# A change to a kernel

A Trainium2 kernel in raw Bass. Each change is traced through the code before it is run; then its result is given, and at the end why.

## The inputs

From the reference program:

~~~python
kernel_name = 'mk_adj_resnorm_d4_adj_r2_8dc669'
~~~

The reference program's inputs, by name, type and shape:

~~~text
x: float32 [32, 256, 256]
adj: float32 [32, 256, 256]
nodemask: bool [32, 256]
L0_gnn_W: float32 [256, 512]
L1_gnn_W1: float32 [256, 256]
L1_gnn_b1: float32 [256]
L1_gnn_W2: float32 [256, 256]
L1_gnn_b2: float32 [256]
L1_gnn_W3: float32 [256, 256]
L1_gnn_b3: float32 [256]
L2_gnn_W_qkv: float32 [256, 1536]
L2_gnn_W_out: float32 [512, 256]
L2_gnn_b_out: float32 [256]
L3_gnn_W_qk: float32 [128, 256]
L3_gnn_W_v: float32 [256, 256]
~~~

## The kernel

This version passes the check below. Parts that the changes do not touch are left out, as marked.

~~~python
from contextlib import ExitStack
import numpy as np
import concourse.bass as bass
from concourse import mybir
F32 = mybir.dt.float32
F32R = mybir.dt.float32r
ALU = mybir.AluOpType
ACT = mybir.ActivationFunctionType
AX = mybir.AxisListType
def graph_blocks_kernel(nc, x_d, adj_d, nodemask, xT_d, adjT_d, w0_d, w123_d, L1_b1, L1_b2, L1_b3, wqkv_d, wout_d,
                        L2_bout, w3_d, out):
    G, N, F = out.shape
    P = 128
    NT = N // P
    FT = F // P
    D = 64
    HEADS = wout_d.shape[0] * wout_d.shape[1] // D
    PAIRS = HEADS // 2
    INNER = HEADS * D
    LN_EPS, DEG_EPS = 1e-5, 1e-6
    MIX = 0.33
    ADJS = 4
    QK_SCALE = D ** -0.5
    BIG = 2.0 ** 100
    L3C = 2 * D + F
    HALF = 16
    assert (N, F, PAIRS, G % 2) == (256, 256, 4, 0)
    out_d = out.rearrange("g (n p) f -> g p n f", p=P)
    ctx = ExitStack()
    with ctx:
        def sb(name, shape, dt=F32):
            return ctx.enter_context(nc.sbuf_tensor(name, shape, dt))
        def sem(name):
            return ctx.enter_context(nc.semaphore(name))
        def sems(name, n=2):
            return [sem(f"{name}_{i}") for i in range(n)]
        w123_raw = sb("w123_raw", [P, 3, FT, F])
        work = sb("work", [P, 2, 2 * NT * 2 * N])
        wqkv_raw = work[:, :, 0:3 * INNER]
        b1_col = sb("b1_col", [P, FT])
        b2_col = sb("b2_col", [P, FT])
        b3_row = sb("b3_row", [P, F])
        bout_row = sb("bout_row", [P, F])
        ident = sb("ident", [P, P])
        one = sb("one", [1, 1])
        minus_half = sb("minus_half", [P, NT])
        eps = sb("eps", [P, NT])
        w0 = [sb(f"w0_{s}", [P, FT, 2 * F], F32R) for s in "hl"]
        w123 = [sb(f"w123_{s}", [P, 3, FT, F], F32R) for s in "hl"]
        wqkv = [sb(f"wqkv_{s}", [P, FT, 3, INNER], F32R) for s in "hl"]
        wout = [sb(f"wout_{s}", [P, PAIRS, F], F32R) for s in "hl"]
        w3 = [sb(f"w3_{s}", [P, FT, L3C], F32R) for s in "hl"]
# ... lines 53 to 68 left out
        adjT = [sb(f"adjT_{s}", [P, ADJS, NT, N], F32R) for s in "hl"]
        sb("space_1", [P, HALF])
        fT = [sb(f"fT_{s}", [P, FT, N], F32R) for s in "hl"]
        sup = [sb(f"sup_{s}", [P, NT, F], F32R) for s in "hl"]
# ... lines 73 to 75 left out
        x1_b3 = sb("x1_b3", [P, NT, F])
        hid = sb("hid", [P, FT, N])
        hidT = [sb(f"hidT_{s}", [P, FT, N], F32R) for s in "hl"]
        x2_pre = sb("x2_pre", [P, NT, F])
        x2 = sb("x2", [P, NT, F])
        x2_bout = sb("x2_bout", [P, 2, NT, F])
        x2T = [sb(f"x2T_{s}", [P, FT, N], F32R) for s in "hl"]
        v_sb = sb("v_sb", [P, NT, INNER])
        w0_raw = v_sb
        qkT = [sb(f"qkT_{s}", [P, 2, 2, N + HALF], F32R)[:, :, :, 0:N] for s in "hl"]
        prob = work[:, 0].rearrange("p (a i h j) -> p a i h j", a=2, i=NT, h=2)
        shift = sb("shift", [P, 2, 2, NT])
        psum_exp = sb("psum_exp", [P, 2, 2, NT])
        rsum = sb("rsum", [P, 2, 2, NT])
        probT = work[:, 1].rearrange("p (a h j i) -> p a h j i", a=2, h=2, j=NT)
        sb("space_2", [P, HALF // 2])
        oT = [sb(f"oT_{s}", [P, PAIRS, N], F32R) for s in "hl"]
        x3_pre = sb("x3_pre", [P, NT, F])
        x3 = sb("x3", [P, NT, F])
        x3T = [sb(f"x3T_{s}", [P, FT, N], F32R) for s in "hl"]
        qkv3 = sb("qkv3", [P, NT, L3C])
        w3_raw = qkv3
# ... lines 98 to 106 left out
        gate_col = sb("gate_col", [P, NT])
        x4_pre = sb("x4_pre", [P, NT, F])
        y_sb = sb("y_sb", [P, 2, NT, F])
        wout_raw = y_sb.rearrange("p b t f -> p (b t) f")
        early_sup, early_hidT = ([o[:, 2 * i:2 * i + 2] for o in oT] for i in range(2))
        def fT_of(g):
            return x3T if g == 1 else fT
        def sup_of(g):
            return early_sup if g == 1 else sup
        def hid_of(g):
            return x3_pre if g == 1 else hid
        def hidT_of(g):
            return early_hidT if g == 1 else hidT
        bn = sb("bn", [P, 4, NT, 6])
        mv = sb("mv", [P, 4, NT, 2])
        rstd = sb("rstd", [P, 4, NT])
        minus_mean = sb("minus_mean", [P, 2, NT])
        centre = sb("centre", [P, 2, NT])
        psum = ctx.enter_context(nc.psum_tensor("psum", [P, 8, 512], F32))
        SUP0 = 0
        SELF = 2
        AGG = 3
        GCN = 5
        X2T = 3
        VALUES = 6
        Y = 4
        X3T = 4
        PROJ3 = 0
        ADJK = 4
        GATE_ROW = 5
        GATE_COL = 5
        SUP = (5, 4, 1)
        HID = (1, 5)
        QK = (3, 6, 1, 0)
        SCORES = (2, 6, 4, 0)
        PROBT = ((6, 1), (7, 6), (2, 3), (5, 0))
        PV = (6, 7, 1, 0)
        MASK = 0
        def bank(n):
            return psum[:, n]
        def bank2(n):
            return psum[:, n:n + 2]
        def psum_row():
            return bank(GATE_ROW)[0:1, 0:N].rearrange("a (t p) -> a p t", t=NT)
        def halves(ap):
            return ap.rearrange("p (a b) -> p a b", a=2)
        dma_w0, dma_w123 = sems("dma_w0"), sems("dma_w123", 3)
# ... lines 154 to 187 left out
        def once(g):
            return min(g + 1, G)
        def nth(g, p):
            return min(PAIRS * g + p + 1, PAIRS * G)
        def nth2(g, p, i):
            return min(2 * (PAIRS * g + p) + i + 1, 2 * PAIRS * G)
        def live(g):
            return 0 <= g < G
        def loaded(g):
            return 16 * (g // 2 + 1)
        def x3_done(eng, g):
            if g < ACT_X3:
                reuse(eng, act_x3, once(g))
            else:
                eng.wait_ge(dve_x[2], g - ACT_X3 + 1)
        def y_done(eng, g):
            if g < ACT_Y:
                reuse(eng, act_y, once(g))
            else:
                eng.wait_ge(dve_y, g - ACT_Y + 1)
        def reuse(eng, semaphore, n):
            if n > 0:
                eng.wait_ge(semaphore, n)
        W0, W1, W2, W3TH, W_QKV, W_OUT, W_LAST = 1, 3, 4, 5, 6, 8, 9
        BIAS_DMAS = 4
        FIRST, LAST = 5, G + 1
        DMA_GATE = G - 3
# ... lines 215 to 217 left out
        def _(sp):
            def fetch(dst, src, g, semaphore):
                sp.dma_start(dst[:, g % 2], src[bass.ds(g, 1)].rearrange("g p n f -> (g p) n f")) \
                    .then_inc(semaphore[g % 2], 16)
            def load_x(g):
                fetch(xT_sb, xT_d, g, dma_xT)
            def load_adjT(g):
                fetch(adjT_sb, adjT_d, g, dma_adjT)
            def load_adj(g):
                fetch(adj_sb, adj_d, g, dma_adj)
            def load_nodes(g):
                fetch(x_sb, x_d, g, dma_x)
                sp.dma_start(mask_row[:, g % 2], nodemask[bass.ds(g, 1)].broadcast_to([P, N])) \
                    .then_inc(dma_mask_row[g % 2], 16)
            def load_rest(g):
                load_adjT(g)
                load_adj(g)
                load_nodes(g)
# ... lines 236 to 245 left out
            def turn_gate(g):
                sp.wait_ge(dve_gate, once(g))
                reuse(sp, act_gate_exp, once(g - 1))
                sp.dma_start(gate_row[:, :, :], minus_gate[:, :]).then_inc(dma_gate_row, 16)
            def turn_gate_probs(g):
                sp.wait_ge(dve_gate_prob, once(g))
                reuse(sp, dve_x4_pre, once(g - 1))
                sp.dma_start(gate_col[:, :], gate_prob[:, :, :]).then_inc(dma_gate_col, 16)
            def store(g):
                b = g % 2
                y_done(sp, g)
                sp.dma_start(out_d[bass.ds(g, 1)].rearrange("g p n f -> (g p) n f"), y_sb[:, b]) \
                    .then_inc(dma_out[b], 16)
            sp.dma_start(mask_all_u8[:, :], nodemask).then_inc(dma_mask, 16)
            load_x(0)
            def load_w0(half):
                sp.dma_start(w0_raw[:, :, (1 - half) * F:(2 - half) * F], w0_d[half]).then_inc(dma_w0[half], 16)
            def load_w123(i):
                sp.dma_start(w123_raw[:, i], w123_d[i]).then_inc(dma_w123[i], 16)
            load_w0(0)
            load_w0(1)
            load_adjT(0)
            load_x(1)
            load_adj(0)
            load_w123(0)
            load_nodes(0)
            load_adjT(1)
            load_w123(1)
# ... lines 274 to 283 left out
            load_nodes(1)
            sp.dma_start(wqkv_raw[:, :, :], wqkv_d).then_inc(dma_wqkv, 16)
            sp.dma_start(wout_raw[:, :, :], wout_d).then_inc(dma_wout, 16)
            sp.dma_start(w3_raw[:, :, :], w3_d).then_inc(dma_w3, 16)
            for k in range(2, G + 6):
                if 0 <= k - 5 < DMA_GATE:
# ... lines 290 to 296 left out
            for b in range(2):
                sp.wait_ge(dma_out[b], 16 * (G // 2))
        @block.gpsimd
        def _(pool):
# ... lines 301 to 324 left out
            def slot(s):
                norm_rstd(3, s - 4)
                norm_rstd(1, s)
                norm_rstd(2, s - 2)
                norm_rstd(0, s + 1)
# ... lines 330 to 345 left out
            def last_graphs():
                norm_rstd(3, G - 3)
                norm_rstd(2, G - 1)
                norm_rstd(3, G - 2)
                norm_rstd(3, G - 1)
# ... lines 351 to 355 left out
        def _(act):
            def copy(dst, src, scale=1.0):
                return nc.scalar.activation(dst, src, ACT.Copy, scale=scale)
            def weight_hi(dst, src):
                return copy(dst, src).then_inc(act_w, 1)
            def w0_hi(half):
                act.wait_ge(dma_w0[half], 16)
                cols = slice((1 - half) * F, (2 - half) * F)
                weight_hi(w0[0][:, :, cols], w0_raw[:, :, cols])
            def w123_hi(i):
                act.wait_ge(dma_w123[i], 16)
                weight_hi(w123[0][:, i], w123_raw[:, i])
            def wqkv_hi(k):
                act.wait_ge(dma_wqkv, 16)
                weight_hi(wqkv[0][:, k].rearrange("p i (h d) -> p i h d", d=D),
                          wqkv_raw[:, k].rearrange("p (h i d) -> p i h d", i=3, d=D))
            def wout_hi():
                act.wait_ge(dma_wout, 16)
                weight_hi(wout[0][:, :, :], wout_raw[:, :, :])
            def w3_hi():
                act.wait_ge(dma_w3, 16)
                weight_hi(w3[0][:, :, :], w3_raw[:, :, :])
            def masks():
                act.wait_ge(dma_mask, 16)
                copy(mask_all[:, :], mask_all_u8[:, :]).then_inc(act_mask_fp, 1)
                act.wait_ge(pe_mask, 1)
                copy(mask_col[:, :, :], bank(MASK)[:, 0:NT * G].rearrange("p (t g) -> p t g", t=NT))
                copy(big_col[:, :, :], bank(MASK)[:, 0:NT * G].rearrange("p (t g) -> p t g", t=NT), scale=BIG) \
                    .then_inc(act_mask, 1)
            def x_hi(g):
                if not live(g):
                    return
                act.wait_ge(dma_xT[g % 2], loaded(g))
                copy(fT_of(g)[0][:, :, :], xT_sb[:, g % 2]).then_inc(act_xT, 1)
            def adj_hi(g):
                if not live(g):
                    return
                act.wait_ge(dma_adjT[g % 2], loaded(g))
                copy(adjT[0][:, g % ADJS], adjT_sb[:, g % 2]).then_inc(act_adjT, 1)
            def degrees(g):
                if not live(g):
                    return
                act.wait_ge(dma_adj[g % 2], loaded(g))
                reuse(act, dve_rdeg, once(g - 1))
                for t in range(NT):
                    last = nc.scalar.activation(adj_junk[:, t], adj_sb[:, g % 2, t], ACT.Copy,
                                                accum_out=deg[:, t:t + 1])
                last.then_inc(act_deg, 1)
            def adj_exp(g):
                if not live(g):
                    return
                act.wait_ge(dma_adj[g % 2], loaded(g))
                reuse(act, dve_extra, once(g - 1))
                nc.scalar.activation(exp_adj[:, :, :], adj_sb[:, g % 2], ACT.Exp, scale=-1.0) \
                    .then_inc(act_exp_adj, 1)
            def mask_bias(g):
                if not live(g):
                    return
                act.wait_ge(dma_mask_row[g % 2], loaded(g))
                if g == 0:
                    act.wait_ge(act_mask, 1)
                for t in range(NT):
                    last = nc.scalar.activation(minus_big[:, g % 2, t], mask_row[:, g % 2], ACT.Copy,
                                                bias=-BIG, scale=big_col[:, t, g:g + 1])
                last.then_inc(act_minus_big, 1)
            def sup0_hi(g):
                if not live(g):
                    return
                if g == 1:
                    act.wait_ge(pe_sup0, once(g))
                elif g == 2:
                    act.wait_ge(pe_sup0, once(g))
                else:
                    reuse(act, pe_gcn, once(g - 1))
                    act.wait_ge(pe_sup0, once(g))
                copy(sup_of(g)[0][:, :, :], halves(bank(SUP0))).then_inc(act_sup0, 1)
            def self_copy(g):
                if not live(g):
                    return
                act.wait_ge(pe_self, once(g))
                reuse(act, dve_agg, once(g - 1))
                copy(self_part[:, :, :], halves(bank(SELF))).then_inc(act_self, 1)
            def x1_hi(g):
                if not live(g):
                    return
                act.wait_ge(dve_x[0], once(g))
                copy(fT_of(g)[0][:, :, :], x1[:, :, :]).then_inc(act_x1_hi, 1)
            def sup_hi(layer, g):
                if not live(g):
                    return
                act.wait_ge(pe_sup[layer], once(g))
                copy(sup_of(g)[0][:, :, :], halves(bank(SUP[layer]))).then_inc(act_sup[layer], 1)
            def hidden(layer, g):
                if not live(g):
# ... lines 450 to 457 left out
            def hidden_hi(layer, g):
                if not live(g):
                    return
                act.wait_ge(act_hid[layer], once(g))
                copy(hidT_of(g)[0][:, :, :], hid_of(g)[:, :, :]).then_inc(act_hid_hi[layer], 1)
            def x2_hi(g):
                if not live(g):
                    return
                act.wait_ge(pe_x2T, once(g))
                copy(x2T[0][:, :, :], halves(bank(X2T))).then_inc(act_x2T, 1)
            def values(g):
                if not live(g):
                    return
                act.wait_ge(pe_v, once(g))
                copy(v_sb[:, :, :], bank2(VALUES), scale=MIX).then_inc(act_v, 1)
            def qk_hi(g, p):
                if not live(g):
                    return
                act.wait_ge(pe_qk, nth(g, p))
                if p == 2:
                    act.wait_ge(pe_scores, nth(g, p - 2))
                copy(qkT[0][:, p % 2], halves(bank(QK[p]))).then_inc(act_qk, 1)
            def exps(g, p, i):
                if not live(g):
                    return
                act.wait_ge(dve_scores, nth2(g, p, i))
                for h in range(2):
                    last = nc.scalar.activation(prob[:, p % 2, i, h], prob[:, p % 2, i, h], ACT.Exp,
                                                bias=shift[:, p % 2, h, i:i + 1], scale=-1.0,
                                                accum_out=psum_exp[:, p % 2, h, i:i + 1])
                last.then_inc(act_exp, 1)
            def probs_t(g, p, h):
                if not live(g):
                    return
                act.wait_ge(pe_probT, nth2(g, p, h))
                copy(probT[:, p % 2, h], halves(bank(PROBT[p][h]))).then_inc(act_probT, 1)
            def out_hi(g, p):
                if not live(g):
                    return
                act.wait_ge(pe_pv, nth(g, p))
                copy(oT[0][:, p], bank(PV[p])[:, 0:N]).then_inc(act_oT, 1)
            def x3_hi(g):
                if not live(g):
                    return
                act.wait_ge(pe_x3T, once(g))
                copy(x3T[0][:, :, :], halves(bank(X3T))).then_inc(act_x3T, 1)
            def tail_qkv(g):
                if not live(g):
                    return
                act.wait_ge(pe_proj3, once(g))
                copy(qkv3[:, :, :], bank2(PROJ3)[:, :, 0:L3C]).then_inc(act_qkv3, 1)
            def gate_exps(g):
                if not live(g):
                    return
                act.wait_ge(dve_gate_shift, once(g))
                row = gate_row if g < DMA_GATE else psum_row()
                nc.scalar.activation(gate_exp[:, :, :], row[:, :, :], ACT.Exp, bias=gate_shift[:, :],
                                     scale=-1.0, accum_out=gate_sum[:, :]).then_inc(act_gate_exp, 1)
            def gate_column(g):
                if g < DMA_GATE:
                    return
                act.wait_ge(pe_gate_col, g - DMA_GATE + 1)
                copy(gate_col[:, :], bank(GATE_COL)[:, 0:NT]).then_inc(act_gate_col, 1)
            def norm_apply(k, g):
                if not live(g) or g >= (ACT_X3 if k == 2 else ACT_Y):
                    return
                act.wait_ge(pool_centre[k - 2], once(g))
                if k == 2:
                    reuse(act, dve_x4_pre, once(g - 1))
                if k == 3:
                    reuse(act, dma_out[g % 2], 16 * (g // 2))
                src, dst = ((x3_pre, x3), (x4_pre, y_sb[:, g % 2]))[k - 2]
                for t in range(NT):
                    last = nc.scalar.activation(dst[:, t], src[:, t], ACT.Identity,
                                                bias=centre[:, k - 2, t:t + 1], scale=rstd[:, k, t:t + 1])
                last.then_inc(act_y if k == 3 else act_x3, 1)
            def slot(s):
                probs_t(s - 3, 2, 0)
# ... lines 536 to 544 left out
                out_hi(s - 3, 3)
                sup_hi(1, s - 1)
                exps(s - 2, 0, 1)
                qk_hi(s - 2, 2)
                gate_exps(s - 4)
                exps(s - 2, 1, 0)
                hidden(1, s - 1)
                hidden_hi(1, s - 1)
                adj_exp(s)
                exps(s - 2, 1, 1)
                mask_bias(s - 1)
                adj_hi(s)
                norm_apply(3, s - 5)
                sup_hi(2, s - 1)
                sup0_hi(s)
                values(s - 2)
                self_copy(s)
                qk_hi(s - 2, 3)
                probs_t(s - 2, 0, 0)
                probs_t(s - 2, 0, 1)
                probs_t(s - 2, 1, 0)
                probs_t(s - 2, 1, 1)
                x2_hi(s - 1)
                norm_apply(2, s - 3)
                exps(s - 2, 2, 0)
                exps(s - 2, 2, 1)
# ... lines 571 to 580 left out
            def first_graphs():
# ... lines 582 to 708 left out
                exps(2, 0, 1)
                exps(2, 1, 0)
                exps(2, 1, 1)
                qk_hi(2, 2)
                gate_exps(0)
                hidden(1, 3)
                hidden_hi(1, 3)
                self_copy(4)
                adj_exp(4)
                sup_hi(2, 3)
                mask_bias(3)
                sup0_hi(4)
                values(2)
                qk_hi(2, 3)
                probs_t(2, 0, 0)
                probs_t(2, 0, 1)
                x2_hi(3)
                probs_t(2, 1, 0)
                probs_t(2, 1, 1)
                norm_apply(2, 1)
                exps(2, 2, 0)
                exps(2, 2, 1)
# ... lines 731 to 787 left out
        def _(dve):
            V_ = nc.vector
            def f32(ap):
                return ap.bitcast(F32)
            def lo(dst, src, hi_part):
                return V_.tensor_tensor(dst, src, f32(hi_part), ALU.subtract)
            def weight_lo(dst, src, hi_part, number, last=True):
                dve.wait_ge(act_w, number)
                step = lo(dst, src, hi_part)
                if last:
                    step.then_inc(dve_w, 1)
            def wqkv_lo(k):
                for i in range(3):
                    weight_lo(wqkv[1][:, k, i].rearrange("p (h d) -> p h d", d=D),
                              wqkv_raw[:, k].rearrange("p (h i d) -> p i h d", i=3, d=D)[:, i],
                              wqkv[0][:, k, i].rearrange("p (h d) -> p h d", d=D), W_QKV + k, last=i == 2)
            def w0_lo(half):
                cols = slice((1 - half) * F, (2 - half) * F)
                weight_lo(w0[1][:, :, cols], w0_raw[:, :, cols], w0[0][:, :, cols], W0 + half)
            def w123_lo(i):
                weight_lo(w123[1][:, i], w123_raw[:, i], w123[0][:, i], W1 + i)
            def wout_lo():
                weight_lo(wout[1][:, :, :], wout_raw[:, :, :], wout[0][:, :, :], W_OUT)
            def w3_lo():
                weight_lo(w3[1][:, :, :], w3_raw[:, :, :], w3[0][:, :, :], W_LAST)
            def norm_sums(k, src):
                for t in range(NT):
                    last = V_.bn_stats(out=bn[:, k, t], in_=src[:, t])
                last.then_inc(dve_bn[k], 1)
            def norm_stats(k, g):
                if not live(g):
                    return
                if k == 0:
                    dve.wait_ge(dve_x1_pre, once(g))
                if k == 1:
                    dve.wait_ge(dve_x2_pre, once(g))
                if k == 2:
                    dve.wait_ge(dve_x3_pre, once(g))
                if k == 3:
                    dve.wait_ge(dve_x4_pre, once(g))
                norm_sums(k, (x1_pre, x2_pre, x3_pre, x4_pre)[k])
            def norm_mean(k, g):
                if not live(g):
                    return
                dve.wait_ge(dve_bn[k], once(g))
                for t in range(NT):
                    last = V_.bn_aggr(out=mv[:, k, t], in_=bn[:, k, t])
                last.then_inc(dve_mv[k], 1)
            def norm_apply(k, g):
                if not live(g):
                    return
                dve.wait_ge(pool_rstd[k], once(g))
                src, dst = ((x1_pre, x1), (x2_pre, x2), (x3_pre, x3), (x4_pre, y_sb[:, g % 2]))[k]
                if k == 2:
                    dve.wait_ge(dve_x4_pre, once(g - 1))
                if k == 3:
                    dve.wait_ge(dma_out[g % 2], 16 * (g // 2))
                for t in range(NT):
                    last = V_.tensor_scalar(dst[:, t], src[:, t], mv[:, k, t, 0:1], rstd[:, k, t:t + 1],
                                            ALU.subtract, ALU.mult)
                last.then_inc(dve_y if k == 3 else dve_x[k], 1)
            def x_lo(g):
                if not live(g):
                    return
                dve.wait_ge(act_xT, once(g))
                lo(fT_of(g)[1][:, :, :], xT_sb[:, g % 2], fT_of(g)[0][:, :, :]).then_inc(dve_xT, 1)
            def adj_lo(g):
                if not live(g):
                    return
                dve.wait_ge(act_adjT, once(g))
                lo(adjT[1][:, g % ADJS], adjT_sb[:, g % 2], adjT[0][:, g % ADJS]).then_inc(dve_adjT, 1)
            def degrees(g):
                if not live(g):
                    return
                dve.wait_ge(act_deg, once(g))
                V_.tensor_scalar(rdeg[:, :], deg[:, :], DEG_EPS, None, ALU.max).then_inc(dve_deg, 1)
                dve.wait_ge(dve_deg, once(g))
                V_.reciprocal(rdeg[:, :], rdeg[:, :]).then_inc(dve_rdeg, 1)
            def adj_sum(g):
                if not live(g):
                    return
                dve.wait_ge(act_exp_adj, once(g))
                V_.tensor_tensor(exp_adj[:, :, :], exp_adj[:, :, :], adj_sb[:, g % 2], ALU.add) \
                    .then_inc(dve_adj_sum, 1)
# ... lines 872 to 879 left out
                for t in range(NT):
                    last = V_.scalar_tensor_tensor(out=extra[:, g % 2, t], in0=mask_row[:, g % 2],
                                                   scalar=mask_col[:, t, g:g + 1], in1=exp_adj[:, t],
                                                   op0=ALU.mult, op1=ALU.mult)
                last.then_inc(dve_extra, 1)
            def sup0_lo(g):
                if not live(g):
                    return
                dve.wait_ge(act_sup0, once(g))
                lo(sup_of(g)[1][:, :, :], halves(bank(SUP0)), sup_of(g)[0][:, :, :]).then_inc(dve_sup0, 1)
            def aggregate(g):
                if not live(g):
                    return
                dve.wait_ge(pe_agg, once(g))
                dve.wait_ge(act_self, once(g))
                dve.wait_ge(dve_rdeg, once(g))
                for t in range(NT):
                    last = V_.scalar_tensor_tensor(out=x1_pre[:, t], in0=bank(AGG)[:, t * F:(t + 1) * F],
                                                   scalar=rdeg[:, t:t + 1], in1=self_part[:, t],
                                                   op0=ALU.mult, op1=ALU.add)
                last.then_inc(dve_agg, 1)
            def relu_residual(g):
                if not live(g):
                    return
                dve.wait_ge(dma_x[g % 2], loaded(g))
                dve.wait_ge(dve_agg, once(g))
                V_.scalar_tensor_tensor(out=x1_pre[:, :, :], in0=x1_pre[:, :, :], scalar=0.0, in1=x_sb[:, g % 2],
                                        op0=ALU.max, op1=ALU.add).then_inc(dve_x1_pre, 1)
            def bias_sum(dst, src, row):
                return V_.tensor_tensor(dst, src, row[:, :].unsqueeze(1).broadcast_to([P, NT, F]), ALU.add)
            def x1_bias(g):
                if not live(g):
                    return
                if g == 0:
                    dve.wait_ge(dma_biases, 16 * BIAS_DMAS)
                bias_sum(x1_b3[:, :, :], x1[:, :, :], b3_row).then_inc(dve_x1_b3, 1)
            def x2_bias(g):
                if not live(g):
                    return
                bias_sum(x2_bout[:, g % 2], x2[:, :, :], bout_row).then_inc(dve_x2_bout, 1)
            def x1_lo(g):
                if not live(g):
                    return
                dve.wait_ge(act_x1_hi, once(g))
                lo(fT_of(g)[1][:, :, :], x1[:, :, :], fT_of(g)[0][:, :, :]).then_inc(dve_x1_lo, 1)
            def sup_lo(layer, g):
                if not live(g):
                    return
                dve.wait_ge(act_sup[layer], once(g))
                lo(sup_of(g)[1][:, :, :], halves(bank(SUP[layer])), sup_of(g)[0][:, :, :]).then_inc(dve_sup[layer], 1)
            def hidden_lo(layer, g):
                if not live(g):
                    return
                dve.wait_ge(act_hid_hi[layer], once(g))
                lo(hidT_of(g)[1][:, :, :], hid_of(g)[:, :, :], hidT_of(g)[0][:, :, :]).then_inc(dve_hid[layer], 1)
            def gcn_out(g):
                if not live(g):
                    return
                dve.wait_ge(pe_gcn, once(g))
                V_.tensor_tensor(x2_pre[:, :, :], halves(bank(GCN)), x1_b3[:, :, :], ALU.add) \
                    .then_inc(dve_x2_pre, 1)
            def x2_lo(g):
                if not live(g):
                    return
                dve.wait_ge(act_x2T, once(g))
                lo(x2T[1][:, :, :], halves(bank(X2T)), x2T[0][:, :, :]).then_inc(dve_x2T, 1)
            def qk_lo(g, p):
                if not live(g):
                    return
                dve.wait_ge(act_qk, nth(g, p))
                lo(qkT[1][:, p % 2], halves(bank(QK[p])), qkT[0][:, p % 2]).then_inc(dve_qk, 1)
            def scores(g, p, i):
                if not live(g):
# ... lines 953 to 961 left out
            def recip_sums(g, p):
                if not live(g):
                    return
                dve.wait_ge(act_exp, nth2(g, p, 1))
                dve.wait_ge(act_exp, nth2(g, p, 0))
                V_.reciprocal(rsum[:, p % 2], psum_exp[:, p % 2]).then_inc(dve_rsum, 1)
            def probs(g, p, h):
                if not live(g):
                    return
                if h == 0:
                    dve.wait_ge(dve_rsum, nth(g, p))
                for i in range(NT):
                    last = V_.scalar_tensor_tensor(out=prob[:, p % 2, i, h], in0=prob[:, p % 2, i, h],
                                                   scalar=rsum[:, p % 2, h, i:i + 1], in1=extra[:, g % 2, i],
                                                   op0=ALU.mult, op1=ALU.add)
                last.then_inc(dve_prob, 1)
            def out_lo(g, p):
                if not live(g):
                    return
                dve.wait_ge(act_oT, nth(g, p))
                lo(oT[1][:, p], bank(PV[p])[:, 0:N], oT[0][:, p]).then_inc(dve_oT, 1)
            def attention_out(g):
                if not live(g):
                    return
                dve.wait_ge(pe_y, once(g))
                x3_done(dve, g - 1)
                dve.wait_ge(dve_x2_bout, once(g))
                V_.tensor_tensor(x3_pre[:, :, :], halves(bank(Y)), x2_bout[:, g % 2], ALU.add) \
                    .then_inc(dve_x3_pre, 1)
            def x3_lo(g):
                if not live(g):
                    return
                dve.wait_ge(act_x3T, once(g))
                lo(x3T[1][:, :, :], halves(bank(X3T)), x3T[0][:, :, :]).then_inc(dve_x3T, 1)
            def tail_k(g):
                if not live(g):
                    return
                dve.wait_ge(act_qkv3, once(g))
                V_.tensor_copy(k3[:, :, 0], qkv3[:, :, D:2 * D]).then_inc(dve_k3_hi, 1)
                dve.wait_ge(dve_k3_hi, once(g))
                lo(k3[:, :, 1], qkv3[:, :, D:2 * D], k3[:, :, 0]).then_inc(dve_k3, 1)
            def tail_gate(g):
                if not live(g):
# ... lines 1005 to 1023 left out
            def gate_probs(g):
                if not live(g):
                    return
                dve.wait_ge(act_gate_exp, once(g))
                V_.reciprocal(gate_rsum[:, :], gate_sum[:, :]).then_inc(dve_gate_rsum, 1)
                dve.wait_ge(dve_gate_rsum, once(g))
                V_.tensor_scalar(gate_prob[:, :, :], gate_exp[:, :, :], gate_rsum[:, :], None, ALU.mult) \
                    .then_inc(dve_gate_prob, 1)
            def tail_out(g):
                if not live(g):
                    return
                if g < DMA_GATE:
                    dve.wait_ge(dma_gate_col, 16 * once(g))
                else:
                    dve.wait_ge(act_gate_col, g - DMA_GATE + 1)
                y_done(dve, g - 1)
                x3_done(dve, g)
                for t in range(NT):
                    last = V_.scalar_tensor_tensor(out=x4_pre[:, t], in0=qkv3[:, t, 2 * D:L3C],
                                                   scalar=gate_col[:, t:t + 1], in1=x3[:, t],
                                                   op0=ALU.mult, op1=ALU.add)
                last.then_inc(dve_x4_pre, 1)
            def slot(s):
# ... lines 1047 to 1057 left out
                recip_sums(s - 4, 0)
                qk_lo(s - 4, 2)
                probs(s - 4, 0, 0)
                probs(s - 4, 0, 1)
                degrees(s - 2)
                hidden_lo(1, s - 3)
                gate_probs(s - 6)
                adj_sum(s - 2)
                recip_sums(s - 4, 1)
                probs(s - 4, 1, 0)
                attention_out(s - 5)
                adj_lo(s - 2)
                sup_lo(2, s - 3)
                norm_stats(2, s - 5)
                probs(s - 4, 1, 1)
                gcn_out(s - 3)
                sup0_lo(s - 2)
                norm_mean(2, s - 5)
                norm_stats(1, s - 3)
                norm_mean(1, s - 3)
                aggregate(s - 2)
                relu_residual(s - 2)
                norm_apply(1, s - 3)
                qk_lo(s - 4, 3)
                tail_out(s - 6)
                norm_stats(0, s - 2)
                norm_mean(0, s - 2)
                scores(s - 4, 2, 0)
                scores(s - 4, 2, 1)
                x2_lo(s - 3)
                norm_apply(0, s - 2)
                scores(s - 4, 3, 0)
                scores(s - 4, 3, 1)
# ... lines 1091 to 1208 left out
            def last_graphs():
# ... lines 1210 to 1222 left out
                hidden_lo(1, G - 2)
                degrees(G - 1)
                qk_lo(G - 3, 2)
                recip_sums(G - 3, 1)
                gate_probs(G - 5)
                probs(G - 3, 0, 1)
                probs(G - 3, 1, 0)
                probs(G - 3, 1, 1)
                adj_lo(G - 1)
                attention_out(G - 4)
                sup_lo(2, G - 2)
                norm_stats(2, G - 4)
                gcn_out(G - 2)
                sup0_lo(G - 1)
                norm_stats(1, G - 2)
                norm_mean(1, G - 2)
                norm_mean(2, G - 4)
                aggregate(G - 1)
                norm_apply(1, G - 2)
                relu_residual(G - 1)
                norm_stats(0, G - 1)
                tail_out(G - 5)
                qk_lo(G - 3, 3)
# ... lines 1246 to 1387 left out
        def _(pe):
            mm = nc.tensor.matmul
            HI, LO = 0, 1
            ALL = ((0, 0), (0, 1), (1, 0))
            LEFT_LATE = (((0, 0), (0, 1)), ((1, 0),))
            RIGHT_LATE = (((0, 0), (1, 0)), ((0, 1),))
            def product(dst, terms, passes=ALL, opens=True, closes=True):
                steps = [(left[a], right[b]) for left, right in terms for a, b in passes]
                for n, (left, right) in enumerate(steps):
                    last = mm(dst, left, right, start=opens and n == 0, stop=closes and n == len(steps) - 1)
                return last
            def cut(parts, *index):
                return [a[index] for a in parts]
            A = slice(None)
            def block_of(i, size=P):
                return slice(i * size, (i + 1) * size)
            def transpose_tiles(dst, src):
                for r in range(2):
                    for t in range(2):
                        last = nc.tensor.transpose(dst[:, r * N + t * P:r * N + (t + 1) * P],
                                                   src[:, t, block_of(r)], ident[:, :])
                return last
            def keep_busy(free_bank, count):
                for _ in range(count):
                    nc.tensor.transpose(bank(free_bank)[:, 0:P], ident[:, :], ident[:, :])
            def nodes_product(dst, left, right, part, late=LEFT_LATE):
                for t in range(NT):
                    last = product(dst[:, t * F:(t + 1) * F],
                                   [(cut(left, A, k, block_of(t)), cut(right, A, k)) for k in range(FT)],
                                   late[part], opens=part == HI and t == 0, closes=part == LO and t == NT - 1)
                return last
            def weights(g, number):
                if g == 0:
                    pe.wait_ge(dve_w, number)
            def mask_columns():
                pe.wait_ge(act_mask_fp, 1)
                for t in range(NT):
                    last = nc.tensor.transpose(bank(MASK)[:, t * G:(t + 1) * G], mask_all[:, block_of(t)],
                                               ident[0:G, 0:G])
                last.then_inc(pe_mask, 1)
            def support0(g, part):
# ... lines 1429 to 1438 left out
                if part == LO:
                    last.then_inc(pe_sup0, 1)
            def self_product(g):
                if not live(g):
                    return
                weights(g, W0 + 1)
                pe.wait_ge(dve_xT, once(g))
                reuse(pe, act_self, once(g - 1))
                for part in (HI, LO):
                    last = nodes_product(bank(SELF), fT_of(g), [w[:, :, 0:F] for w in w0], part)
                last.then_inc(pe_self, 1)
            def aggregate(g, part):
                if not live(g):
                    return
                if part == HI:
                    pe.wait_ge(act_sup0, once(g))
                    pe.wait_ge(dve_adjT, once(g))
                    pe.wait_ge(act_adjT, once(g))
                    reuse(pe, dve_scores, nth2(g - 2, 0, 1))
                else:
                    pe.wait_ge(dve_sup0, once(g))
                last = nodes_product(bank(AGG), [a[:, g % ADJS] for a in adjT], sup_of(g), part, RIGHT_LATE)
                if part == LO:
                    last.then_inc(pe_agg, 1)
            def mix(g, part):
                if not live(g):
                    return
                if part == HI:
                    pe.wait_ge(act_x1_hi, once(g))
                    reuse(pe, dve_x2_pre, once(g - 1))
                else:
                    pe.wait_ge(dve_x1_lo, once(g))
                last = nodes_product(bank(SUP[0]), fT_of(g), [a[:, g % ADJS] for a in adjT], part)
                if part == LO:
                    last.then_inc(pe_sup[0], 1)
            def support(layer, g, part):
                if not live(g):
                    return
                if part == HI:
                    weights(g, W1 + layer)
                    if layer == 2:
                        reuse(pe, dve_qk, nth(g - 1, layer))
                    if layer == 1:
                        reuse(pe, dve_gate, once(g - 3))
                        pe.wait_ge(act_hid_hi[0], once(g))
                    if layer == 2:
                        pe.wait_ge(act_hid_hi[1], once(g))
                else:
                    if layer == 1:
                        pe.wait_ge(dve_hid[0], once(g))
                    if layer == 2:
                        pe.wait_ge(dve_hid[1], once(g))
                last = nodes_product(bank(SUP[layer]), hidT_of(g), [w[:, layer] for w in w123], part)
                if part == LO:
                    last.then_inc(pe_sup[layer], 1)
# ... lines 1494 to 1509 left out
            def gcn_out(g, part):
                if not live(g):
                    return
                if part == HI:
                    pe.wait_ge(act_sup[2], once(g))
                else:
                    pe.wait_ge(dve_sup[2], once(g))
                last = nodes_product(bank(GCN), [a[:, g % ADJS] for a in adjT], sup_of(g), part, RIGHT_LATE)
                if part == LO:
                    last.then_inc(pe_gcn, 1)
            def x2_transpose(g):
                if not live(g):
                    return
                pe.wait_ge(dve_x[1], once(g))
                transpose_tiles(bank(X2T), x2).then_inc(pe_x2T, 1)
            def values(g, part):
                if not live(g):
                    return
                if part == HI:
                    weights(g, W_QKV + 1)
                    if g == 31:
                        pe.wait_ge(act_probT, nth2(g, 1, 1))
                        pe.wait_ge(act_x2T, once(g))
                    else:
                        pe.wait_ge(act_x2T, once(g))
                        pe.wait_ge(dve_scores, nth2(g, 1, 1))
                else:
                    pe.wait_ge(dve_x2T, once(g))
                for t in range(NT):
                    last = product(bank(VALUES + t), [(cut(x2T, A, k, block_of(t)), cut(wqkv, A, k, 2)) for k in range(FT)],
                                   LEFT_LATE[part], opens=part == HI, closes=part == LO)
                if part == LO:
                    last.then_inc(pe_v, 1)
            def qk(g, p):
                if not live(g):
                    return
                weights(g, W_QKV + 1)
                if (p, g) == (2, 31):
                    reuse(pe, act_qkv3, once(g - 2))
                    pe.wait_ge(dve_x2T, once(g))
                else:
                    pe.wait_ge(dve_x2T, once(g))
                    if p == 1:
                        reuse(pe, dve_oT, nth(g - 1, p - 1))
                    if p == 2:
                        reuse(pe, act_oT, nth(g - 1, p))
                        reuse(pe, dve_oT, nth(g - 1, p))
                    if p == 0:
                        pe.wait_ge(act_x2T, once(g))
                for i in range(2):
                    last = product(bank(QK[p])[:, i * N:(i + 1) * N],
                                   [(cut(wqkv, A, k, i, block_of(p)), cut(x2T, A, k)) for k in range(FT)])
                last.then_inc(pe_qk, 1)
# ... lines 1563 to 1588 left out
            def probs_t(g, p, h):
                if not live(g):
                    return
                if (p, h, g) == (0, 0, 31):
                    pe.wait_ge(dve_prob, nth2(g, 0, 0))
                else:
                    pe.wait_ge(dve_prob, nth2(g, p, h))
                    if p == 1 and h == 1:
                        pe.wait_ge(act_probT, nth2(g, p - 1, 0))
                    if p == 2 and h == 1:
                        pe.wait_ge(act_qk, nth(g + 1, p - 2))
                        pe.wait_ge(dve_qk, nth(g + 1, p - 2))
                    if p == 0 and h == 0:
                        pe.wait_ge(act_v, once(g))
                    if p == 3 and h == 1:
                        reuse(pe, act_qkv3, once(g - 1))
                transpose_tiles(bank(PROBT[p][h]), prob[:, p % 2, :, h]).then_inc(pe_probT, 1)
# ... lines 1606 to 1627 left out
            def project_out(g, part):
                if not live(g):
                    return
                if part == HI:
                    weights(g, W_OUT)
                    pe.wait_ge(dve_oT, nth(g, 2))
                    pe.wait_ge(dve_oT, nth(g, 1))
                    pe.wait_ge(dve_oT, nth(g, 0))
                else:
                    pe.wait_ge(dve_oT, nth(g, 3))
                for t in range(NT):
                    last = product(bank(Y)[:, t * F:(t + 1) * F],
                                   [(cut(oT, A, p, block_of(t)), cut(wout, A, p)) for p in ((0, 1, 2), (3,))[part]],
                                   opens=part == HI and t == 0, closes=part == LO and t == NT - 1)
                if part == LO:
                    last.then_inc(pe_y, 1)
            def x3_transpose(g):
                if not live(g):
                    return
                pe.wait_ge(dve_scores, nth2(g + 1, 2, 1))
                x3_done(pe, g)
                transpose_tiles(bank(X3T), x3).then_inc(pe_x3T, 1)
# ... lines 1650 to 1677 left out
            def gate_row(g):
                if g < DMA_GATE:
                    return
                pe.wait_ge(dve_gate, once(g))
                for t in range(NT):
                    last = nc.tensor.transpose(bank(GATE_ROW)[0:1, t * P:(t + 1) * P], minus_gate[:, t:t + 1],
                                               ident[:, :])
                last.then_inc(pe_gate_row, 1)
            def gate_column(g):
                if g < DMA_GATE:
                    return
                pe.wait_ge(dve_gate_prob, once(g))
                pe.wait_ge(act_gate_exp, once(g))
                for t in range(NT):
                    last = nc.tensor.transpose(bank(GATE_COL)[:, t:t + 1], gate_prob[:, :, t], one[:, :])
                last.then_inc(pe_gate_col, 1)
            def slot(s):
# ... lines 1695 to 1708 left out
                support0(s - 1, HI)
                hidden(1, s - 2, HI)
                hidden(1, s - 2, LO)
                support0(s - 1, LO)
                self_product(s - 1)
                project_out(s - 4, HI)
                project_out(s - 4, LO)
                support(2, s - 2, HI)
                support(2, s - 2, LO)
                values(s - 3, HI)
                gcn_out(s - 2, HI)
                gcn_out(s - 2, LO)
                values(s - 3, LO)
                aggregate(s - 1, HI)
                aggregate(s - 1, LO)
                qk(s - 3, 3)
                probs_t(s - 3, 0, 0)
                probs_t(s - 3, 0, 1)
                probs_t(s - 3, 1, 0)
                x2_transpose(s - 2)
                probs_t(s - 3, 1, 1)
                scores(s - 3, 2)
                scores(s - 3, 3)
                attend(s - 3, 0)
# ... lines 1733 to 1950 left out
_INS = ["x", "adj", "nodemask", "xT", "adjT", "w0", "w123", "L1_gnn_b1", "L1_gnn_b2", "L1_gnn_b3", "wqkv", "wout",
        "L2_gnn_b_out", "w3"]
def kernel(**inputs):
# ... lines 1954 to 1957 left out
    def by_partition(a):
        return a.reshape(a.shape[:-2] + (-1, 128, a.shape[-1])).swapaxes(-3, -2)
# ... lines 1960 to 1971 left out
    for name in _INS:
        a = _np.ascontiguousarray(inputs[name])
        arrays[f"in_{name}"] = a
        args.append(nc.dram_tensor(f"in_{name}", a.shape, _mybir.dt.from_np(a.dtype), kind="ExternalInput").ap())
    args.append(nc.dram_tensor("out_0", out_shape, F32, kind="ExternalOutput").ap())
# ... lines 1977 to 1980 left out
~~~

## The check

Each version is built for the chip and then run in the instruction-level simulator with its race detector on. The run must end, and the outputs must be finite and agree with the reference within bounds. A version can fail by a data race, a semaphore race, a deadlock, NaN or inf, wrong values, a read of memory that it has not written, or a refusal by the build. The simulator fills memory that was never written with NaN and refuses most reads of bytes that still belong to an earlier tile.

## Change 1, to the kernel above

~~~diff
--- before.py
+++ after.py
@@ -34,7 +34,7 @@
             return ctx.enter_context(nc.semaphore(name))
         def sems(name, n=2):
             return [sem(f"{name}_{i}") for i in range(n)]
-        w123_raw = sb("w123_raw", [P, 3, FT, F])
+        sup0 = [sb(f"sup0_{s}", [P, NT, F], F32R) for s in "hl"]
         work = sb("work", [P, 2, 2 * NT * 2 * N])
         wqkv_raw = work[:, :, 0:3 * INNER]
         b1_col = sb("b1_col", [P, FT])
@@ -82,6 +82,8 @@
         x2T = [sb(f"x2T_{s}", [P, FT, N], F32R) for s in "hl"]
         v_sb = sb("v_sb", [P, NT, INNER])
         w0_raw = v_sb
+        w123_raw = [a.rearrange("p (k f) -> p k f", k=FT)
+                    for a in (work[:, 0, 3 * INNER:], work[:, 1, 3 * INNER:])] + [x2_bout[:, 1]]
         qkT = [sb(f"qkT_{s}", [P, 2, 2, N + HALF], F32R)[:, :, :, 0:N] for s in "hl"]
         prob = work[:, 0].rearrange("p (a i h j) -> p a i h j", a=2, i=NT, h=2)
         shift = sb("shift", [P, 2, 2, NT])
@@ -113,6 +115,8 @@
             return x3T if g == 1 else fT
         def sup_of(g):
             return early_sup if g == 1 else sup
+        def sup0_of(g):
+            return sup0 if g >= OWN_SUP0 else sup_of(g)
         def hid_of(g):
             return x3_pre if g == 1 else hid
         def hidT_of(g):
@@ -123,6 +127,7 @@
         minus_mean = sb("minus_mean", [P, 2, NT])
         centre = sb("centre", [P, 2, NT])
         psum = ctx.enter_context(nc.psum_tensor("psum", [P, 8, 512], F32))
+        OWN_SUP0 = 3
         SUP0 = 0
         SELF = 2
         AGG = 3
@@ -261,7 +266,7 @@
             def load_w0(half):
                 sp.dma_start(w0_raw[:, :, (1 - half) * F:(2 - half) * F], w0_d[half]).then_inc(dma_w0[half], 16)
             def load_w123(i):
-                sp.dma_start(w123_raw[:, i], w123_d[i]).then_inc(dma_w123[i], 16)
+                sp.dma_start(w123_raw[i], w123_d[i]).then_inc(dma_w123[i], 16)
             load_w0(0)
             load_w0(1)
             load_adjT(0)
@@ -364,7 +369,7 @@
                 weight_hi(w0[0][:, :, cols], w0_raw[:, :, cols])
             def w123_hi(i):
                 act.wait_ge(dma_w123[i], 16)
-                weight_hi(w123[0][:, i], w123_raw[:, i])
+                weight_hi(w123[0][:, i], w123_raw[i])
             def wqkv_hi(k):
                 act.wait_ge(dma_wqkv, 16)
                 weight_hi(wqkv[0][:, k].rearrange("p i (h d) -> p i h d", d=D),
@@ -421,14 +426,8 @@
             def sup0_hi(g):
                 if not live(g):
                     return
-                if g == 1:
-                    act.wait_ge(pe_sup0, once(g))
-                elif g == 2:
-                    act.wait_ge(pe_sup0, once(g))
-                else:
-                    reuse(act, pe_gcn, once(g - 1))
-                    act.wait_ge(pe_sup0, once(g))
-                copy(sup_of(g)[0][:, :, :], halves(bank(SUP0))).then_inc(act_sup0, 1)
+                act.wait_ge(pe_sup0, once(g))
+                copy(sup0_of(g)[0][:, :, :], halves(bank(SUP0))).then_inc(act_sup0, 1)
             def self_copy(g):
                 if not live(g):
                     return
@@ -552,13 +551,13 @@
                 hidden_hi(1, s - 1)
                 adj_exp(s)
                 exps(s - 2, 1, 1)
+                adj_hi(s)
+                sup0_hi(s)
+                sup_hi(2, s - 1)
+                norm_apply(3, s - 5)
                 mask_bias(s - 1)
-                adj_hi(s)
-                norm_apply(3, s - 5)
-                sup_hi(2, s - 1)
-                sup0_hi(s)
+                self_copy(s)
                 values(s - 2)
-                self_copy(s)
                 qk_hi(s - 2, 3)
                 probs_t(s - 2, 0, 0)
                 probs_t(s - 2, 0, 1)
@@ -715,9 +714,9 @@
                 hidden_hi(1, 3)
                 self_copy(4)
                 adj_exp(4)
+                sup0_hi(4)
                 sup_hi(2, 3)
                 mask_bias(3)
-                sup0_hi(4)
                 values(2)
                 qk_hi(2, 3)
                 probs_t(2, 0, 0)
@@ -805,7 +804,7 @@
                 cols = slice((1 - half) * F, (2 - half) * F)
                 weight_lo(w0[1][:, :, cols], w0_raw[:, :, cols], w0[0][:, :, cols], W0 + half)
             def w123_lo(i):
-                weight_lo(w123[1][:, i], w123_raw[:, i], w123[0][:, i], W1 + i)
+                weight_lo(w123[1][:, i], w123_raw[i], w123[0][:, i], W1 + i)
             def wout_lo():
                 weight_lo(wout[1][:, :, :], wout_raw[:, :, :], wout[0][:, :, :], W_OUT)
             def w3_lo():
@@ -886,7 +885,7 @@
                 if not live(g):
                     return
                 dve.wait_ge(act_sup0, once(g))
-                lo(sup_of(g)[1][:, :, :], halves(bank(SUP0)), sup_of(g)[0][:, :, :]).then_inc(dve_sup0, 1)
+                lo(sup0_of(g)[1][:, :, :], halves(bank(SUP0)), sup0_of(g)[0][:, :, :]).then_inc(dve_sup0, 1)
             def aggregate(g):
                 if not live(g):
                     return
@@ -1064,20 +1063,20 @@
                 gate_probs(s - 6)
                 adj_sum(s - 2)
                 recip_sums(s - 4, 1)
+                adj_lo(s - 2)
                 probs(s - 4, 1, 0)
+                sup0_lo(s - 2)
+                sup_lo(2, s - 3)
                 attention_out(s - 5)
-                adj_lo(s - 2)
-                sup_lo(2, s - 3)
                 norm_stats(2, s - 5)
-                probs(s - 4, 1, 1)
                 gcn_out(s - 3)
-                sup0_lo(s - 2)
-                norm_mean(2, s - 5)
                 norm_stats(1, s - 3)
                 norm_mean(1, s - 3)
                 aggregate(s - 2)
+                norm_mean(2, s - 5)
+                norm_apply(1, s - 3)
+                probs(s - 4, 1, 1)
                 relu_residual(s - 2)
-                norm_apply(1, s - 3)
                 qk_lo(s - 4, 3)
                 tail_out(s - 6)
                 norm_stats(0, s - 2)
@@ -1457,7 +1456,7 @@
                     reuse(pe, dve_scores, nth2(g - 2, 0, 1))
                 else:
                     pe.wait_ge(dve_sup0, once(g))
-                last = nodes_product(bank(AGG), [a[:, g % ADJS] for a in adjT], sup_of(g), part, RIGHT_LATE)
+                last = nodes_product(bank(AGG), [a[:, g % ADJS] for a in adjT], sup0_of(g), part, RIGHT_LATE)
                 if part == LO:
                     last.then_inc(pe_agg, 1)
             def mix(g, part):
@@ -1715,12 +1714,12 @@
                 project_out(s - 4, LO)
                 support(2, s - 2, HI)
                 support(2, s - 2, LO)
-                values(s - 3, HI)
+                aggregate(s - 1, HI)
+                aggregate(s - 1, LO)
                 gcn_out(s - 2, HI)
                 gcn_out(s - 2, LO)
+                values(s - 3, HI)
                 values(s - 3, LO)
-                aggregate(s - 1, HI)
-                aggregate(s - 1, LO)
                 qk(s - 3, 3)
                 probs_t(s - 3, 0, 0)
                 probs_t(s - 3, 0, 1)
~~~

### Trace

Step 1. The hunks, in order.
- SBUF: `w123_raw` [P,3,FT,F] is removed and `sup0` (two F32R [P,NT,F]) is added.
- `w123_raw` becomes a list over `work[:, 0, 1536:]`, `work[:, 1, 1536:]` and `x2_bout[:, 1]`.
- `sup0_of(g)` and `OWN_SUP0 = 3` are new.
- `load_w123`, `w123_hi` and `w123_lo` index the list.
- `sup0_hi` loses its wait on `pe_gcn` and writes `sup0_of`. `sup0_lo` and PE `aggregate` use `sup0_of`.
- ACT `slot`: adj_hi, sup0_hi, sup_hi(2), norm_apply(3), mask_bias, self_copy, values. ACT `first_graphs`: sup0_hi(4) goes ahead of sup_hi(2, 3).
- DVE `slot`: adj_lo, sup0_lo and sup_lo(2) move up; probs(1,1) moves down; norm_mean(2) and norm_apply(1) shift.
- PE `slot`: aggregate(s-1) moves ahead of gcn_out(s-2), and values HI goes behind gcn_out.

Step 2. Space and shapes. Removed: 3·2·256·4 = 6144 bytes per partition. Added: 2·2·256·4 = 4096. The total shrinks. A `work` row has 2·2·2·256 = 2048 elements, and 2048 − 3·512 = 512 = FT·F, so the rearrangement with k=2 fits. `x2_bout[:, 1]` is [P,2,256], the same shape. `x2_bout` is created before the list. This closes.

Step 3. Do the aliases collide? `wqkv_raw` ends at column 1536 in each half, so it is disjoint. Columns 1536.. of `work[:, 0]` are prob[a=1, i=1], first written by DVE scores(0,1,1), behind `w123_lo(0)` in the dependency chain through layer weights. Columns 1536.. of `work[:, 1]` are probT[a=1, h=1], written by ACT after `pe_probT`. That follows support(1,0), which waits `dve_w` at W1+1 = 4, meaning `w123_lo(1)` is done. `x2_bout[:, 1]` is first written by x2_bias(1) on DVE, while `w123_lo(2)` is needed by support(2,0). The exact first_graphs order is left out, but the data chain gives the order.

Step 4. Is `sup0` reused too soon now that `pe_gcn` is not awaited? sup0_hi(g) waits `pe_sup0` ≥ g+1. In PE order support0(g) follows aggregate(g-1), the last PE reader. The Trainium skill's TensorE page states that matmuls start and complete in program order. aggregate(g-1, LO) had waited `dve_sup0` ≥ g, which covers the DVE read. Graphs 0, 1 and 2 keep their former buffers and waits (for g=0 the reuse count was 0). Closed by `pe.wait_ge(dve_sup0, once(g))`.

Step 5. `sup` itself: does sup_hi(0,g) still follow gcn_out(g-1)? It waits for mix(g), which needs x1 of g and so comes after aggregate(g). In the steady slot gcn_out(g-1) directly follows aggregate(g), ahead of any mix(g). PE completion order covers it.

Step 6. PSUM after the moves.
- Bank 3: aggregate(s-1) waits `dve_scores` of (s-3,0,1), past the qk_lo(s-3,0) read. The ACT read of PROBT[2][1] precedes sup0_hi on ACT, which aggregate HI awaits. x2_transpose(s-2) writes bank 3 after `dve_x[1]`, and DVE still places aggregate before norm_apply(1).
- Bank 0: qk(s-3,3) follows aggregate LO, which waited for sup0_lo.
- Bank 1: probs_t(s-3,0,1) follows gcn_out LO, which waited `dve_sup[2]`.
- Bank 4: probs(1,1) still follows attention_out on DVE. The PE wait before probs_t(s-3,1,1) therefore covers the bank before scores(s-3,2).

No bank conflict shows.

Step 7. Steady-state cycles, PE slot s = 10. PE issues aggregate(9), then gcn_out(8). ACT slot 9 gives adj_hi(9), sup0_hi(9), sup_hi(2,8). DVE slot 11 gives adj_lo(9), probs(7,1,0), sup0_lo(9), sup_lo(2,8), then gcn_out(8). sup0_lo comes ahead of the wait on `pe_gcn`, so PE can finish aggregate(9) and go on. norm_mean(1,8) also precedes norm_mean(2,6), matching the Pool order of norm_rstd(1) then norm_rstd(2). No cycle.

Step 8. First trips. ACT `first_graphs` holds sup0_hi(4), so ACT's loop begins at slot 5 = FIRST. For PE, slot 5 holds aggregate(4), whose sup0_hi(4) is now ahead of sup_hi(2,3). If DVE slot 5 meets an older PE order for graph 3, sup0_lo(3) needs only `act_sup0`, which no longer depends on `pe_gcn`. No cycle there.

Step 9. Last trips. DVE `last_graphs` is printed and untouched: `gcn_out(G - 2)`, then `sup0_lo(G - 1)`. gcn_out(G-2) waits `pe_gcn` ≥ G-1, and dve_sup0 reaches G only from sup0_lo(G-1) behind it. Which PE order pairs with it? If PE `slot(G)` runs, it issues `aggregate(s - 1, LO)` = aggregate(G-1, LO), waiting `dve_sup0` ≥ G, before `gcn_out(s - 2, HI)` = gcn_out(G-2). PE then waits for DVE's sup0_lo(G-1), while DVE waits for PE's gcn_out(G-2). With G = 32: PE needs dve_sup0 = 32 while it stands at 31, and DVE needs pe_gcn = 31 while it stands at 30. Neither can move. Before the change PE issued gcn_out(G-2) first, so the pair was consistent.

Step 10. Does PE run slot(G)? The loop lines are left out. The printed constants are `FIRST, LAST = 5, G + 1`. Pool's last_graphs starts at norm_rstd(3, G-3) and norm_rstd(2, G-1). These follow slot(G), which gives norm_rstd(3, G-4) and norm_rstd(2, G-2), so Pool's loop runs through G = LAST-1. DVE's last_graphs resumes at hidden_lo(1, G-2) and degrees(G-1), exactly slot G+1, so its loop ends at G as well. A PE loop over the same range reaches slot(G). Only a PE loop ending at G-1, with the old order in its own last_graphs, would avoid the cycle. The left-out span 1733–1950 has about 217 lines for the slot's tail, the first graphs and the last ones. That suits a PE loop that includes slot(G) better than one that leaves another full slot of about 50 calls there. This is strong inference, not a printed line.

Step 11. Do ACT's calls rescue it? sup0_hi(G-1) only supplies `act_sup0`. DVE is a strict FIFO, and sup0_lo(G-1) sits behind the blocked gcn_out. Nothing else increments `dve_sup0` or `pe_gcn`.

Step 12. Weighing. Aliases, banks and reuse of `sup0` close. The one failing place is the seam between the reordered PE slot and the unchanged DVE last_graphs, which would stop on every schedule if PE's loop uses LAST. The forecast is a deadlock at the last graph. The remaining doubt is the unprinted PE loop bound.

Verdict before the run: it deadlocks (chance of passing: 24 in 100).

### Result

The version deadlocked.

~~~text
DeadlockException: Deadlock detected!
simulate(): machine quiescent with 57 timeline(s) still parked — deadlock:
  core 0 I-10297: parked on SemWait { wait: SyncWait { sync_type: semaphore, id: 148, ant_name: Some("pe_gcn"), wait_mode: sem_ge_imm, wait_value: Some(31), wait_reg: None }, receive_overhead_ns: 7 }
  core 0 I-1369: parked on SemWait { wait: SyncWait { sync_type: semaphore, id: 237, ant_name: Some("dve_mv_1"), wait_mode: sem_ge_imm, wait_value: Some(31), wait_reg: None }, receive_overhead_ns: 35 }
[cut]
~~~

## Trying a fix

Step 9 found this: `pe_gcn` ≥ 31 is the wait of DVE `gcn_out(G - 2)` for graph 30, ahead of `sup0_lo(G - 1)`. `dve_mv_1` ≥ 31 is Pool's `norm_rstd(1, 30)`, stuck downstream. Swapping the two DVE calls supplies the missing `dve_sup0` = 32.

~~~diff
--- before.py
+++ after.py
@@ -1232,6 +1232,6 @@
                 sup_lo(2, G - 2)
                 norm_stats(2, G - 4)
+                sup0_lo(G - 1)
                 gcn_out(G - 2)
-                sup0_lo(G - 1)
                 norm_stats(1, G - 2)
                 norm_mean(1, G - 2)
~~~

`sup0_lo(31)` then needs only `act_sup0` = 32, which ACT can give before `sup_hi(2, 30)`. PE can finish `aggregate(31, LO)`, issue `gcn_out(30)` and release DVE. `adj_lo` and `attention_out` already stand ahead of both calls. No count or space changes. The remaining risk is a second misordered pair or a race in the unprinted last graphs, hidden by this stop; that risk looks small. Chance of passing: 86 in 100.

The patched version passed the check.

The run confirms the swap: with `sup0_lo(G - 1)` ahead of `gcn_out(G - 2)` the check passes, and no second fault appeared; the patched version was not run on a chip. It cures the fault and keeps every line of the change. `sup_lo(2, G - 2)` may stay ahead of `sup0_lo(G - 1)`, since the PE slot issues `support(2, s - 2, LO)`, on which it depends, before `aggregate(s - 1, HI)`. That `norm_rstd(1, 30)` holds the wait on `dve_mv_1` is likely, not printed: its body is left out.

## Why change 1 failed

A wait in an in-order queue also holds back every later call of that queue, so when each of two engines supplies something that the other waits for, they must not both place their wait ahead of the call that supplies the other. This comes from code order plus the Trainium skill's PSUM page: VectorE's queue is strict FIFO and TensorE's matmuls keep program order. Before the change, the PE slot issued gcn_out(s-2) before aggregate(s-1), which matched the DVE tail. A chip would hang on the same waits; not run.

The trace in hindsight. The forecast was right, and step 9 decided it; its values recount correctly. Step 10 rested on left-out loop lines and on a guess from the length of the unprinted span. The message's graph 30 agrees with PE running the new order for the last pair, and the patched version, which swaps only the two DVE calls of step 9, passed. Steps 3 and 8 rested partly on left-out lines of first_graphs; the deadlock fell at graph 30, so the run got past the start-up.

To carry over. When two calls are swapped in one engine's steady slot, compare the new order with the partner engine's peeled last section as well, for the graph pair where one engine is still in its loop and the other has left it.
